# A change to a kernel

A Trainium2 kernel in raw Bass. Each change is traced through the code before it is run; then its result is given, and at the end why.

## The inputs

From the reference program:

~~~python
kernel_name = 'mk_xattn_seq_d1_seqx_r2_f32fa6'
~~~

The reference program's inputs, by name, type and shape:

~~~text
x: float32 [2, 2048, 640]
ctx_768: float32 [2, 128, 384]
L0_xattn_Wq: float32 [640, 640]
L0_xattn_Wk: float32 [384, 640]
L0_xattn_Wv: float32 [384, 640]
L0_xattn_Wq_ca: float32 [4, 640]
L0_xattn_Wk_ca: float32 [384, 640]
L0_xattn_Wv_ca: float32 [384, 640]
L0_xattn_Wout: float32 [640, 640]
L0_xattn_b_out: float32 [640]
~~~

## The kernel

This version passes the check below. Parts that the changes do not touch are left out, as marked.

~~~python
import numpy as np
import concourse.bass as bass
from concourse import mybir
from contextlib import ExitStack
F32, F32R = mybir.dt.float32, mybir.dt.float32r
ALU, ACT, AX = mybir.AluOpType, mybir.ActivationFunctionType, mybir.AxisListType
P = 128
B, S, H = 2, 2048, 640
NH, D = 8, 80
CAD = 384
NT = 4
NK = P - NT
SCALE = float(D) ** -0.5
TILES = S // P
KT = H // P
CT = CAD // P
SETS, R = 2, 4
# ... lines 18 to 20 left out
HALF = H // 2
CHUNKS = TILES // 2
ES = 2 * R
# ... lines 24 to 33 stand in the diff
    return [(i, c) for i in range(TILES)
# ... lines 35 to 40 stand in the diff
            return ctx.enter_context(nc.sbuf_tensor(name, shape, dt))
        def sem(name):
            return ctx.enter_context(nc.semaphore(name))
        ident = sb("ident", [P, P])
        one = sb("one", [P, 1])
# ... lines 46 to 53 stand in the diff
        xin = sb("xin", [P, 2, H])
        xb = sb("xb", [P, 4, R, D + 1])
# ... lines 56 to 62 left out
        with nc.sbuf_tensor("gk", [P, 4, P], F32R) as gk:
            pass
        p2x = sb("p2x", [P, TILES, NH, NT])
        with nc.sbuf_tensor("s2", [P, CT * NH, NT], F32) as s2, nc.sbuf_tensor("e2", [P, CT * NH, NT], F32) as e2:
            pass
        mpart = sb("mpart", [P, CHUNKS, CT * NH])
        mraw = sb("mraw", [P, CT, NH])
        caT = sb("caT", [P, B, CT, NT])
        rl = sb("rl", [P, CT, NH])
        m2 = sb("m2", [P, CT * NH])
        l2 = sb("l2", [P, CT * NH])
        r2 = sb("r2", [P, CT * NH])
        p2 = sb("p2", [P, CT, NH * NT])
        with nc.sbuf_tensor("ex", [P, TILES, NH, NK], F32) as ex:
# ... lines 77 to 106 stand in the diff
        def scores_of(u):
            return PS[:, 4 + 2 * u:6 + 2 * u, :]
# ... lines 109 to 111 left out
        def e_half(half):
            return half[:, 0:ES * CAD].rearrange("p (r n) -> p r n", r=ES)
        def xb_half(half):
# ... lines 115 to 122 stand in the diff
            return raws[:, :, n, half * R // 2:(half + 1) * R // 2, :]
        def nsum_of(h):
# ... lines 125 to 134 stand in the diff
        ctx_in_s, wkv_in_s, wq_in_s, wout_in_s = sem("ctx_loaded"), [sem("wk_loaded"), sem("wv_loaded")], [sem("wq_loaded0"), sem("wq_loaded1")], sem("wout_loaded")
        caT_made = sem("caT_made")
        ctxT_ps, ctxT_made, as_hi, as_made = sem("ctxT_ps"), sem("ctxT_made"), sem("as_hi"), sem("as_made")
        wqT_ps, wqT_made = sem("wqT_ps"), sem("wqT_made")
        kv_ps, kv_made = sem("kv_ps"), sem("kv_made")
        raw_ps, raw_made_a, raw_made_d = sem("raw_ps"), sem("raw_made_a"), sem("raw_made_d")
        mmh_made, mml_made, mmg_hi, mmg_made, wk2_made = sem("mmh_made"), sem("mml_made"), sem("mmg_hi"), sem("mmg_made"), sem("wk2_made")
        x_in = [sem("x_in0"), sem("x_in1")]
        xT_ps, xTh_made, xTl_made = sem("xT_ps"), sem("xTh_made"), sem("xTl_made")
# ... lines 144 to 150 stand in the diff
        xh_made, xl_made, ehi_made, elo_made, elo3_made = (sem("xh_made"), sem("xl_made"), sem("ehi_made"), sem("elo_made"),
                                                           sem("elo3_made"))
        rows_zero, aTs_zero = sem("rows_zero"), sem("aTs_zero")
        kept, reload_in, aTm_zero, aTm_ps, aTm_made = (sem("kept"), sem("reload_in"), sem("aTm_zero"), sem("aTm_ps"),
# ... lines 155 to 157 left out
        gk_made, sT_ps, e_made, pv_done, eh3_made = sem("gk_made"), sem("sT_ps"), sem("e_made"), sem("pv_done"), sem("eh3_made")
# ... lines 159 to 161 left out
        probs_made, pT_ps, pTh_made, pTl_made = sem("probs_made"), sem("pT_ps"), sem("pTh_made"), sem("pTl_made")
        out_ps, res_made = sem("out_ps"), sem("res_made")
        stored = [sem("stored0"), sem("stored1")]
        block = ctx.enter_context(nc.Block())
        x_rows = x.rearrange("b s n -> (b s) n")
        out_rows = out.rearrange("b s n -> (b s) n")
        @block.sync
        def _(sp):
            sp.dma_start(wqca_in[:, :], wqca).then_inc(stored[0], 16)
            for f in range(2):
                sp.dma_start(wq_in[:, :, f * HALF:(f + 1) * HALF], wq[:, f * HALF:(f + 1) * HALF].rearrange("(j p) n -> p j n", p=P))\
                    .then_inc(wq_in_s[f], 16)
# ... lines 174 to 184 stand in the diff
            load_x(0, 1, 1)
            for j in range(KT):
# ... lines 187 to 194 stand in the diff
                    for u in range(2):
                        sp.wait_ge(xT_ps, i + (b * TILES + u - 1))
                        load_x(b, i + u, u)
                for s in range(SETS):
# ... lines 199 to 205 left out
                    with sp.Fori(1, TILES // 4) as nkt:
                        kt = nkt * 4
                        for k in range(4):
                            sp.wait_ge(xl_made, kt + (b * 2 * TILES + s * TILES + k - 3))
                            load_xb(kt + k, k)
# ... lines 211 to 219 stand in the diff
                def store_and_load(steps):
                    with steps as ni:
# ... lines 222 to 232 left out
                for u in range(2):
                    store(TILES - 2 + u, u)
# ... lines 235 to 241 stand in the diff
            nc.gpsimd.memset(one[:, :], 1.0).then_inc(ident0, 1)
            nc.gpsimd.memset(ident[:, :], 0.0).then_inc(ident0, 1)
# ... lines 244 to 247 left out
            nc.gpsimd.affine_select(out=headmask[:, :, :], in_=headmask[:, :, :], compare_op=ALU.is_ge, fill=0.0, base=0,
                                    pattern=[[P, KT], [-D, NH]], channel_multiplier=1).then_inc(ident0, 1)
# ... lines 250 to 258 stand in the diff
                base = (CAD - 1) * P * i - (S - 1) * P * c
# ... lines 260 to 262 left out
            for n, (i, c) in enumerate(pairs):
                base = (CAD - 1) * P * i - (S - 1) * P * c
# ... lines 265 to 270 stand in the diff
                                            one[:, 0:1].broadcast_to([P, P]), ALU.mult).then_inc(gk_made, 1)
# ... lines 272 to 295 left out
                for s in range(SETS):
# ... lines 297 to 310 left out
                    with pool.Fori(1, TILES // 4 - 1) as nkt:
                        kt = nkt * 4
                        for k in range(4):
# ... lines 314 to 319 stand in the diff
                    nc.gpsimd.tensor_tensor(probs[:, u, :, 0:NK], ex[:, bass.ds(i, 1)].rearrange("p a h k -> p (a h) k"),
                                            rinv[:, bass.ds(i, 1), :].rearrange("p a h -> p (a h)").unsqueeze(2)
# ... lines 322 to 334 left out
        def _(act):
# ... lines 336 to 342 left out
            with act.Fori(0, B) as b:
# ... lines 344 to 357 left out
                def soft(i, u):
                    act.wait_ge(negmax_made, b * TILES + i + 1)
                    for h in range(NH):
                        last = nc.scalar.activation(
                            ex[:, bass.ds(i, 1), h, :].rearrange("p a k -> p (a k)"),
                            scores_of(u)[:, h // R, (h % R) * NK:(h % R + 1) * NK], ACT.Exp,
                            bias=negmax[:, u, h:h + 1], scale=SCALE, accum_out=sums[:, u, h:h + 1])
                    last.then_inc(exp_made, 1)
# ... lines 366 to 386 left out
                with act.Fori(1, TILES // 2 - 1) as ni:
                    i = ni * 2
                    for u in range(2):
                        xT(i + (u + 2), u)
                        soft(i + u, u)
# ... lines 392 to 402 stand in the diff
                    act.wait_ge(xb_in[k], b * 128 + (kt - k) * 4 + 16)
                    nc.scalar.activation(xb_half(mm_hi)[:, k, :], xb[:, k].rearrange("p r d -> p (r d)"), ACT.Copy)\
# ... lines 405 to 414 left out
                def key_exps(kt, k, next_x=True, sums_of=None):
                    for r in range(R):
# ... lines 417 to 420 left out
                        if sums_of is not None and r == (2, 0)[k]:
# ... lines 422 to 429 stand in the diff
                        key_exps(at + k, k, sums_of=(0 if s and k < 2 else None))
# ... lines 431 to 438 left out
                def hT(c):
# ... lines 440 to 483 stand in the diff
            nc.vector.memset(gs[:, :, :, 16:18], 1.0).then_inc(gs_set, 1)
            dve.wait_ge(ctxT_ps, 1)
            nc.vector.tensor_copy(ctxT[:, :, :, :].rearrange("p c b n -> p (c b n)"), flat(4)[:, 0:B * CAD]).then_inc(ctxT_made, 1)
            dve.wait_ge(ctxT_made, 1)
# ... lines 488 to 496 stand in the diff
            with dve.Fori(0, B) as b:
# ... lines 498 to 502 left out
                def mm_low(n):
                    dve.wait_ge(mmh_made, b * KT * SETS + n + 1)
                    nc.vector.tensor_tensor(mm(mm_lo)[:, n // 2, n % 2, 0:SW].rearrange("p (r k) -> p r k", r=R), raw[:, n, :, 0:NK],
                                            mm(mm_hi)[:, n // 2, n % 2, 0:SW].bitcast(F32).rearrange("p (r k) -> p r k", r=R),
                                            ALU.subtract).then_inc(mml_made, 1)
                def gs_half(u, s, lo):
# ... lines 509 to 523 stand in the diff
                        nc.vector.tensor_copy(gs_half(u, s, 0).bitcast(F32R), g_rep(u, s)).then_inc(gs_hi, 1)
                    dve.wait_ge(gs_hi, b * 2 * TILES + i * 2 + 2)
# ... lines 526 to 534 stand in the diff
                def inv(i, u):
# ... lines 536 to 552 left out
                dve.wait_ge(caT_made, 1)
                dve.wait_ge(gs_set, 4)
                def as_half(c, lo):
                    return as_[:, c, :, 0:16].rearrange("p h (a l t) -> p h a l t", a=2, l=2)[:, :, :, lo, :]
                def ca(c):
                    return caT[:, bass.ds(b, 1), c, :].rearrange("p a t -> p (a t)").unsqueeze(1).unsqueeze(1)\
                        .broadcast_to([P, NH, 2, NT])
                for c in range(CT):
                    nc.vector.tensor_copy(as_half(c, 0).bitcast(F32R), ca(c)).then_inc(as_hi, 1)
                dve.wait_ge(as_hi, (b + 1) * CT)
# ... lines 563 to 577 left out
# ... lines 578 to 589 stand in the diff
                nc.vector.tensor_reduce(mraw[:, :, :].rearrange("p c h -> p (c h)"), mpart[:, :, :].rearrange("p k n -> p n k"),
# ... lines 591 to 630 left out
                def value_rows(c):
                    at = (0, 2, 0)[c]
                    ps = PS[:, at:at + 2, 0:R * (D + 1)].rearrange("p s (r d) -> p s r d", r=R)
                    dve.wait_ge(nT_ps, b * CT + c + 1)
                    nc.vector.reciprocal(rl[:, c, :].rearrange("p (s r) -> p s r", s=SETS), ps[:, :, :, D]).then_inc(rl_made, 1)
                    dve.wait_ge(rl_made, b * CT + c + 1)
                    for s in range(SETS):
# ... lines 638 to 649 stand in the diff
                dve.wait_ge(m2_made, b + 1)
                nc.vector.tensor_tensor(s2[:, :, :], sc2, m2[:, :].unsqueeze(2).broadcast_to([P, CT * NH, NT]), ALU.subtract).then_inc(s2_made, 1)
# ... lines 652 to 655 left out
# ... lines 656 to 688 stand in the diff
            pe.wait_ge(stored[0], 16)
            pe.wait_ge(ident_made, 1)
            for j in range(KT):
                last = nc.tensor.transpose(PS[:, 0, j * NT:(j + 1) * NT], wqca_in[:, j * P:(j + 1) * P], ident[0:NT, 0:NT])
            last.then_inc(wca_ps, 1)
            pe.wait_ge(wca_made, 1)
            for h in range(NH):
# ... lines 696 to 699 left out
                for j in range(KT):
                    last = nc.tensor.transpose(flat(2 * (h % 2))[0:D, j * P:(j + 1) * P], wq_in[:, j, h * D:(h + 1) * D], ident[:, :])
                last.then_inc(wqT_ps, 1)
            pe.wait_ge(ctx_in_s, 16)
            for c in range(CT):
                for b in range(B):
                    last = nc.tensor.transpose(flat(4)[:, (c * B + b) * P:(c * B + b + 1) * P], ctx_tok[:, b, c * P:(c + 1) * P],
# ... lines 707 to 727 stand in the diff
                for r in range(R):
                    h = (n % 2) * R + r
# ... lines 730 to 736 stand in the diff
                def xT(i, u, first=False):
                    pe.wait_ge(x_in[u], b * TILES * 16 + (i - u) * 8 + 16)
# ... lines 739 to 805 left out
                with pe.Fori(1, TILES // 2 - 1) as ni:
                    i = ni * 2 + 1
                    for u in range(2):
# ... lines 809 to 830 stand in the diff
                    for c in range(CT):
# ... lines 832 to 887 left out
                def values_T(c):
                    pe.wait_ge(hs1_made, b * CT + c + 1)
                    for j in range(KT):
# ... lines 891 to 911 stand in the diff
                    for j in range(KT):
# ... lines 913 to 925 stand in the diff
                for n, (i, c) in enumerate(pairs):
                    last = mul(PS[:, p2x_bank(i), i * 32:(i + 1) * 32], sel[:, n, :], p2[:, c, :],
                               start=(n == 0 or pairs[n - 1][0] != i), stop=(n + 1 == len(pairs) or pairs[n + 1][0] != i))
                    if n + 1 == len(pairs) or (i, pairs[n + 1][0]) == (1, 2):
# ... lines 930 to 961 stand in the diff
# ... lines 962 to 973 left out
~~~

## The check

Each version is built for the chip and then run in the instruction-level simulator with its race detector on. The run must end, and the outputs must be finite and agree with the reference within bounds. A version can fail by a data race, a semaphore race, a deadlock, NaN or inf, wrong values, a read of memory that it has not written, or a refusal by the build. The simulator fills memory that was never written with NaN and refuses most reads of bytes that still belong to an earlier tile.

## Change 1, to the kernel above

~~~diff
--- before.py
+++ after.py
@@ -24,10 +24,14 @@
 AHEAD = 6
 UNITS = CT * NH // 2
 HALVES = (range(UNITS // 2), range(UNITS // 2, UNITS))
-VW_ORDER = [14, 15] + list(range(14))
+GROUPS = TILES // 2
+G2 = 2 * P
 RAW_AT = 2 * -(-KT * SETS * R * P // (2 * NH * NK))
-RELOADS = 16 * (1 + KT)
+RELOADS = 16 * KT
 MXB = CHUNKS * UNITS
+def head_pieces():
+    return [[(h, max(h * D, j * P) - j * P, min((h + 1) * D, (j + 1) * P) - j * P) for h in range(NH)
+             if h * D < (j + 1) * P and (h + 1) * D > j * P] for j in range(KT)]
 def gather_pairs():
     index = np.linspace(0, CAD - 1, S).astype(np.int64)
     assert (index == (np.arange(S) * (CAD - 1)) // (S - 1)).all()
@@ -35,6 +39,9 @@
             for c in range(index[i * P] // P, index[i * P + P - 1] // P + 1)]
 def build(nc, x, ctx_in, wq, wk, wv, wqca, wkca, wvca, wout, bout, out):
     pairs = gather_pairs()
+    pieces = head_pieces()
+    first_piece = [sum(len(pieces[k]) for k in range(j)) for j in range(KT + 1)]
+    NP = first_piece[KT]
     ctx = ExitStack()
     with ctx:
         def sb(name, shape, dt=F32):
@@ -46,8 +53,12 @@
         headmask = sb("headmask", [P, KT, NH])
         wca = sb("wca", [P, KT, NH, NT])
         sel = sb("sel", [P, len(pairs), P])
-        vT = sb("vT", [P, NH, P])
-        wh = sb("wh", [P, NH, H])
+        with nc.sbuf_tensor("wh", [P, NH, H], F32) as wh:
+            pass
+        wo_hi = sb("wo_hi", [P, KT, H], F32R)
+        with nc.sbuf_tensor("wo_in", [P, KT, H], F32) as wo_in:
+            pass
+        wo_lo = sb("wo_lo", [P, KT, H], F32R)
         mm_hi = sb("mm_hi", [P, KT * SETS * BANK], F32R)
         mm_lo = sb("mm_lo", [P, KT * SETS * BANK], F32R)
         wk2 = sb("wk2", [P, KT, NH, NT])
@@ -77,30 +88,33 @@
             pass
         with (nc.sbuf_tensor("wq_in", [P, KT, H], F32) as wq_in, nc.sbuf_tensor("wkv_in", [P, 4, CT, H], F32) as wkv_in,
               nc.sbuf_tensor("ctx_tok", [P, B, CAD], F32) as ctx_tok, nc.sbuf_tensor("ctxT", [P, CT, B, P], F32) as ctxT,
-              nc.sbuf_tensor("ones_row", [1, P], F32) as ones_row, nc.sbuf_tensor("wqca_in", [NT, H], F32) as wqca_in):
+              nc.sbuf_tensor("v_tok", [P, B, H], F32) as v_tok, nc.sbuf_tensor("v_ca", [B * NT, H], F32) as v_ca,
+              nc.sbuf_tensor("wqca_in", [NT, H], F32) as wqca_in):
             pass
         with nc.sbuf_tensor("raws", [P, B, KT * SETS, R, P], F32) as raws:
             raw, raw_next = raws[:, 0], raws[:, 1]
         reserve_ex = sb("reserve_ex", [P, TILES * NH * NK])
-        with nc.sbuf_tensor("hs1", [P, CT, NH, D], F32) as hs1:
+        with (nc.sbuf_tensor("res", [P, 2, H], F32) as res, nc.sbuf_tensor("v_in", [P, H], F32) as v_in,
+              nc.sbuf_tensor("bias", [P, H], F32) as bias):
             pass
         xT_hi = sb("xT_hi", [P, 2, KT, P], F32R)
         xT_lo = sb("xT_lo", [P, 2, KT, P], F32R)
-        with nc.sbuf_tensor("kT", [P, NH, B, P], F32) as kT, nc.sbuf_tensor("vT_next", [D, NH, P], F32) as vT_next:
+        with nc.sbuf_tensor("kT", [P, NH, B, P], F32) as kT:
             pass
         with nc.sbuf_tensor("gT", [P, SETS, S], F32R) as gT:
             with nc.sbuf_tensor("aTm", [P, R, CAD], F32R) as aTm:
                 pass
             with nc.sbuf_tensor("e", [P, ES, CAD], F32) as e:
                 pass
+            with nc.sbuf_tensor("hs1", [P, CT, NH, D], F32) as hs1:
+                pass
         with nc.sbuf_tensor("ns0", [D + 1, R, CAD], F32) as ns0, nc.sbuf_tensor("ns1", [D + 1, R, CAD], F32) as ns1:
             pass
         with nc.sbuf_tensor("hs1T", [P, CT, KT, P], F32) as hs1T:
             pass
         probs = sb("probs", [P, 2, NH, P])
-        pT_hi = sb("pT_hi", [P, 2, NH, P], F32R)
-        pT_lo = sb("pT_lo", [P, 2, NH, P], F32R)
-        res = sb("res", [P, 2, H])
+        pT_hi = sb("pT_hi", [P, NH, 2, P], F32R)
+        pT_lo = sb("pT_lo", [P, NH, 2, P], F32R)
         PS = ctx.enter_context(nc.psum_tensor("PS", [P, 8, BANK], F32))
         def flat(first, banks=2):
             return PS[:, first:first + banks, :].rearrange("p b n -> p (b n)")
@@ -115,8 +129,10 @@
             return half[:, ES * CAD:ES * CAD + 4 * R * (D + 1)].rearrange("p (k n) -> p k n", k=4)
         def mm(half):
             return half[:, :].rearrange("p (k s n) -> p k s n", k=KT, s=SETS)
-        def vw(half):
-            return half[:, :].rearrange("p (h f n) -> p h f n", h=NH, f=2)
+        def vp(half):
+            return half[:, 0:NP * P].rearrange("p (k n) -> p k n", k=NP)
+        def oT(half):
+            return half[:, NP * P:NP * P + KT * G2].rearrange("p (j n) -> p j n", j=KT)
         def raw_ps_of(n, half):
             return PS[:, 2 * (n % 4) + half, :].rearrange("p (r b k) -> p b r k", r=R // 2, b=B)
         def raw_to(n, half):
@@ -125,10 +141,8 @@
             return (ns0, ns1)[h // R][:, h % R, :]
         def p2x_bank(i):
             return 2 if i < 2 else 5
-        def vw_bank(n):
-            return (4 if VW_ORDER.index(n) < 2 else 6) + n % 2
         raw_kept = nc.dram_tensor("raw_kept", (P, KT * SETS, R, P), F32, kind="Internal").ap()
-        vT_kept = nc.dram_tensor("vT_kept", (D, NH, P), F32, kind="Internal").ap()
+        v_kept = nc.dram_tensor("v_kept", (B, P, H), F32, kind="Internal").ap()
         sel_made, mask_made, gs_set = sem("sel_made"), sem("mask_made"), sem("gs_set")
         ident0, ident_made = sem("ident0"), sem("ident_made")
         wca_ps, wca_made = sem("wca_ps"), sem("wca_made")
@@ -144,7 +158,10 @@
         sc_ps, top_made, negmax_made, exp_made = sem("sc_ps"), sem("top_made"), sem("negmax_made"), sem("exp_made")
         gs_hi, gs_made, gT_ps, gT_made = sem("gs_hi"), sem("gs_made"), sem("gT_ps"), sem("gT_made")
         rinv_made = sem("rinv_made")
-        vw_ps, vwh_made, vwl_made = sem("vw_ps"), sem("vwh_made"), sem("vwl_made")
+        v_ps, v_made, v_saved, v_loaded, bias_in = sem("v_ps"), sem("v_made"), sem("v_saved"), sem("v_loaded"), sem("bias_in")
+        wo_hi_made, wo_made, vp_zero, vph_made, vpl_made = (sem("wo_hi_made"), sem("wo_made"), sem("vp_zero"), sem("vph_made"),
+                                                            sem("vpl_made"))
+        oT_ps, oTh_made, oTl_made, xbias = sem("oT_ps"), sem("oTh_made"), sem("oTl_made"), sem("xbias")
         aT_ps, aT_made = sem("aT_ps"), sem("aT_made")
         mx_ps, mx_made, asm_hi, asm_made = sem("mx_ps"), sem("mx_made"), sem("asm_hi"), sem("asm_made")
         xb_in = [sem(f"xb_in{k}") for k in range(4)]
@@ -174,11 +191,6 @@
             sp.dma_start(ctx_tok[:, :, :], ctx_in.rearrange("b t n -> t b n")).then_inc(ctx_in_s, 16)
             for w, ready in ((wk, 0), (wkca, 1), (wv, 2), (wvca, 3)):
                 sp.dma_start(wkv_in[:, ready], w.rearrange("(c p) n -> p c n", p=P)).then_inc(wkv_in_s[ready // 2], 16)
-            sp.wait_ge(mask_made, 3)
-            sp.wait_ge(rows_zero, 3)
-            sp.dma_start(vT[D:D + 1, 0, :], ones_row[:, :]).then_inc(stored[1], 16)
-            sp.wait_ge(kv_made, 2 * NH)
-            sp.dma_start(vT_kept, vT_next[:, :, :]).then_inc(reload_in, 16)
             def load_x(b, i, u):
                 sp.dma_start(xin[:, u, :], x_rows[bass.ds(i * P + b * S, P), :]).then_inc(x_in[u], 16)
             load_x(0, 0, 0)
@@ -187,8 +199,11 @@
                 sp.wait_ge(raw_made_a, (j + 1) * SETS)
                 sp.wait_ge(raw_made_d, (j + 1) * SETS)
                 sp.dma_start(raw_kept[:, j * SETS:(j + 1) * SETS], raw_next[:, j * SETS:(j + 1) * SETS]).then_inc(kept, 16)
-            sp.dma_start(wh[0:D, :, :], wout.rearrange("(h d) n -> d h n", d=D)).then_inc(wout_in_s, 16)
-            sp.dma_start(wh[D:D + 1, 0, :], bout.rearrange("(a n) -> a n", a=1)).then_inc(wout_in_s, 16)
+            sp.dma_start(wo_in[:, :, :], wout.rearrange("(j p) n -> p j n", p=P)).then_inc(wout_in_s, 16)
+            sp.wait_ge(v_made, 3)
+            sp.dma_start(v_kept[:, 0:NK].rearrange("b k n -> k b n"), v_tok[0:NK, :, :]).then_inc(v_saved, 16)
+            for b in range(B):
+                sp.dma_start(v_kept[b, NK:P], v_ca[b * NT:(b + 1) * NT, :]).then_inc(v_saved, 16)
             for b in range(B):
                 with sp.Fori(1, TILES // 2) as ni:
                     i = ni * 2
@@ -211,9 +226,10 @@
                 sp.wait_ge(xT_ps, (b + 1) * TILES)
                 load_x(b, 0, 0)
                 load_x(b, 1, 1)
-                if b + 1 < B:
-                    sp.wait_ge(vw_ps, (b + 1) * 2 * NH)
-                    sp.dma_start(vT[0:D], vT_kept).then_inc(reload_in, 16)
+                sp.wait_ge(sc_ps, (b + 1) * TILES)
+                sp.wait_ge(v_saved, 48)
+                sp.dma_start(v_in[:, :], v_kept[b]).then_inc(v_loaded, 16)
+                sp.dma_start(bias[:, :], bout.partition_broadcast(P)).then_inc(bias_in, 16)
                 def store(i, u):
                     sp.wait_ge(res_made, i + (b * TILES + 2))
                     sp.dma_start(out_rows[bass.ds(i * P + b * S, P), :], res[:, u, :]).then_inc(stored[u], 16)
@@ -235,7 +251,7 @@
                     if b + 1 < B:
                         load_x(b + 1, u, u)
             for u in range(2):
-                sp.wait_ge(stored[u], 16 + B * TILES // 2 * 16)
+                sp.wait_ge(stored[u], (1 - u) * 16 + B * TILES // 2 * 16)
             sp.wait_ge(kept, KT * 16)
         @block.gpsimd
         def _(pool):
@@ -250,9 +266,6 @@
             pool.wait_ge(ident0, 4)
             nc.gpsimd.affine_select(out=headmask[:, :, :], in_=headmask[:, :, :], compare_op=ALU.is_gt, fill=0.0, base=D,
                                     pattern=[[-P, KT], [D, NH]], channel_multiplier=-1).then_inc(mask_made, 1)
-            nc.gpsimd.memset(ones_row[:, :], 1.0).then_inc(mask_made, 1)
-            pool.wait_ge(mask_made, 2)
-            nc.gpsimd.memset(ones_row[:, NK:P], 0.0).then_inc(mask_made, 1)
             nc.gpsimd.memset(sel[:, :, :], 1.0).then_inc(sel_made, 1)
             pool.wait_ge(sel_made, 1)
             for n, (i, c) in enumerate(pairs):
@@ -265,6 +278,12 @@
                 nc.gpsimd.affine_select(out=sel[:, n, :], in_=sel[:, n, :], compare_op=ALU.is_gt, fill=0.0,
                                         base=(S - 1) - base, pattern=[[-(CAD - 1), P]],
                                         channel_multiplier=S - 1).then_inc(sel_made, 1)
+            pool.wait_ge(wout_in_s, 16)
+            for j in range(KT):
+                nc.gpsimd.tensor_tensor(wo_hi[:, j, :], wo_in[:, j, :], one[:, 0:1].broadcast_to([P, H]), ALU.mult).then_inc(wo_hi_made, 1)
+            for j in range(KT):
+                pool.wait_ge(wo_hi_made, j + 1)
+                nc.gpsimd.tensor_tensor(wo_lo[:, j, :], wo_in[:, j, :], wo_hi[:, j, :].bitcast(F32), ALU.subtract).then_inc(wo_made, 1)
             with pool.Fori(0, B) as b:
                 def key_stack(s, kt, k):
                     nc.gpsimd.tensor_tensor(gk[:, k, :], gT[:, s, bass.ds(kt * P, P)].bitcast(F32),
@@ -314,6 +333,14 @@
                             step(kt, k)
                     for k in range(4):
                         step(TILES - 4, k, last=True)
+                pool.wait_ge(pv_done, (b + 1) * 128)
+                for half in (mm_hi, mm_lo):
+                    nc.gpsimd.memset(vp(half).bitcast(F32), 0.0).then_inc(vp_zero, 1)
+                for j in range(KT):
+                    for k, (h, c0, c1) in enumerate(pieces[j]):
+                        pool.wait_ge(vph_made, b * NP + first_piece[j] + k + 1)
+                        nc.gpsimd.tensor_tensor(vp(mm_lo)[:, first_piece[j] + k, c0:c1], v_in[:, j * P + c0:j * P + c1],
+                                                vp(mm_hi)[:, first_piece[j] + k, c0:c1].bitcast(F32), ALU.subtract).then_inc(vpl_made, 1)
                 pool.wait_ge(rinv_made, (b + 1) * TILES)
                 pool.wait_ge(s2_ps, b + 1)
                 def normalise(i, u, p2x_part=None):
@@ -392,11 +419,6 @@
                         g(i + u)
                 soft(TILES - 2, 0)
                 g(TILES - 2)
-                def vw_high(*ns):
-                    for n in ns:
-                        act.wait_ge(vw_ps, b * 2 * NH + VW_ORDER.index(n) + 1)
-                        nc.scalar.activation(vw(mm_hi)[:, n // 2, n % 2, :], PS[:, vw_bank(n), 0:HALF], ACT.Copy).then_inc(vwh_made, 1)
-                vw_high(14, 15)
                 g(TILES - 1)
                 soft(TILES - 1, 1)
                 def x_high(kt, k):
@@ -422,8 +444,6 @@
                             take_sums(sums_of, (0, 2)[k])
                     nc.scalar.activation(e_half(mm_hi)[:, k % 2 * R + R - 1, :], PS[:, 3 + R, 0:CAD], ACT.Exp, scale=SCALE)\
                         .then_inc(eh3_made, 1)
-                for u in range(2):
-                    act.wait_ge(stored[u], b * TILES // 2 * 16 + 16)
                 for s in range(SETS):
                     at = s * TILES
                     for k in range(4):
@@ -440,44 +460,58 @@
                     act.wait_ge(hT_ps, b * CT + c + 1)
                     nc.scalar.activation(hs1T[:, c].rearrange("p k n -> p (k n)"), flat((4, 2, 4)[c])[:, 0:H],
                                          ACT.Copy).then_inc(hT_made, 1)
-                vw_high(0, 1, 2, 3)
+                def v_high(j):
+                    for k, (h, c0, c1) in enumerate(pieces[j]):
+                        nc.scalar.activation(vp(mm_hi)[:, first_piece[j] + k, c0:c1], v_in[:, j * P + c0:j * P + c1], ACT.Copy)\
+                            .then_inc(vph_made, 1)
+                act.wait_ge(v_loaded, b * 16 + 16)
+                act.wait_ge(vp_zero, b * 2 + 2)
+                v_high(0)
                 hT(0)
-                vw_high(4, 5)
+                v_high(1)
                 hT(1)
-                vw_high(6, 7)
+                v_high(2)
                 hT(2)
-                vw_high(8, 9)
+                v_high(3)
+                v_high(4)
                 act.wait_ge(s2_made, b + 1)
                 nc.scalar.activation(e2[:, :, :], s2[:, :, :], ACT.Exp, scale=SCALE).then_inc(e2_made, 1)
-                vw_high(10, 11)
-                def pT(i, u, ring=True):
+                def pT(i, u, g):
                     act.wait_ge(pT_ps, b * TILES + i + 1)
-                    if ring:
-                        act.wait_ge(out_ps, b * TILES + i + (-1))
-                    nc.scalar.activation(pT_hi[:, u].rearrange("p h n -> p (h n)"), flat(2 * u), ACT.Copy).then_inc(pTh_made, 1)
-                pT(0, 0, False)
-                vw_high(12, 13)
-                pT(1, 1, False)
-                with act.Fori(1, TILES // 2) as ni:
-                    i = ni * 2
-                    for u in range(2):
-                        pT(i + u, u)
+                    act.wait_ge(oT_ps, b * GROUPS * KT + g * KT)
+                    nc.scalar.activation(pT_hi[:, :, u, :], flat(0).rearrange("p (h n) -> p h n", h=NH), ACT.Copy).then_inc(pTh_made, 1)
+                def oT_high(g, first=False):
+                    if not first:
+                        act.wait_ge(out_ps, b * TILES + g * 2)
+                    for j in range(KT):
+                        act.wait_ge(oT_ps, b * GROUPS * KT + g * KT + (j + 1))
+                        nc.scalar.activation(oT(mm_hi)[:, j, :], PS[:, 2 + j % 2, 0:G2], ACT.Copy).then_inc(oTh_made, 1)
+                pT(0, 0, 0)
+                pT(1, 1, 0)
+                oT_high(0, True)
+                pT(2, 0, 1)
+                pT(3, 1, 1)
+                with act.Fori(1, GROUPS - 1) as g:
+                    oT_high(g)
+                    pT(g * 2 + 2, 0, g + 1)
+                    pT(g * 2 + 3, 1, g + 1)
+                oT_high(GROUPS - 1)
         @block.vector
         def _(dve):
             nc.vector.memset(gs[:, :, :, :], 0.0).then_inc(gs_set, 1)
             nc.vector.memset(wh[64:P], 0.0).then_inc(rows_zero, 1)
             dve.wait_ge(wca_ps, 1)
-            dve.wait_ge(mask_made, 3)
+            dve.wait_ge(mask_made, 1)
             for j in range(KT):
                 last = nc.vector.tensor_tensor(wca[:, j], PS[:, 0, j * NT:(j + 1) * NT].unsqueeze(1).broadcast_to([P, NH, NT]),
                                                headmask[:, j, :].unsqueeze(2).broadcast_to([P, NH, NT]), ALU.mult)
             last.then_inc(wca_made, 1)
-            for rows in (kT, vT):
-                nc.vector.memset(rows[64:P], 0.0).then_inc(rows_zero, 1)
+            nc.vector.memset(kT[64:P], 0.0).then_inc(rows_zero, 1)
             nc.vector.memset(as_[:, :, :, :], 0.0).then_inc(gs_set, 1)
             nc.vector.memset(xb[:, :, :, :], 1.0).then_inc(gs_set, 1)
             nc.vector.memset(aTs[:, :, :, :].bitcast(F32), 0.0).then_inc(aTs_zero, 1)
-            nc.vector.memset(res[:, :, :], 0.0).then_inc(res_made, 1)
+            nc.vector.memset(mpart[:, :, :], 0.0).then_inc(res_made, 1)
+            dve.wait_ge(res_made, 1)
             nc.vector.memset(mpart[:, :, :], 0.0).then_inc(mx_made, 1)
             nc.vector.memset(mraw[:, :, :], 0.0).then_inc(mx_made, 1)
             dve.wait_ge(gs_set, 1)
@@ -488,9 +522,12 @@
             nc.vector.tensor_copy(caT[:, :, :, :], ctxT[:, :, :, NK:P].rearrange("p c b t -> p b c t")).then_inc(caT_made, 1)
             for h in range(NH):
                 dve.wait_ge(kv_ps, h + 1)
-                nc.vector.tensor_copy(kT[0:D, h].rearrange("p b n -> p (b n)"), PS[0:D, 4 + h % 4, 0:B * P])
-                for b, to in enumerate((vT, vT_next)):
-                    nc.vector.tensor_copy(to[0:D, h], PS[0:D, 4 + h % 4, (B + b) * P:(B + b + 1) * P]).then_inc(kv_made, 1)
+                nc.vector.tensor_copy(kT[0:D, h].rearrange("p b n -> p (b n)"), PS[0:D, 4 + h % 4, 0:B * P]).then_inc(kv_made, 1)
+            for b in range(B):
+                dve.wait_ge(v_ps, b + 1)
+                nc.vector.tensor_copy(v_tok[:, b].rearrange("p (f n) -> p f n", f=2), PS[:, 2 * b:2 * b + 2, 0:HALF]).then_inc(v_made, 1)
+            dve.wait_ge(v_ps, B + 1)
+            nc.vector.tensor_copy(v_ca[:, :].rearrange("p (f n) -> p f n", f=2), PS[0:B * NT, 4:6, 0:HALF]).then_inc(v_made, 1)
             for n in range(KT * SETS):
                 dve.wait_ge(raw_ps, n + 1)
                 nc.vector.tensor_copy(raw_to(n, 1), raw_ps_of(n, 1)).then_inc(raw_made_d, 1)
@@ -509,15 +546,14 @@
                     return gs[:, u, s * R:(s + 1) * R, 8 * lo:8 * lo + 8].rearrange("p r (a t) -> p r a t", a=2)
                 def g_rep(u, s):
                     return g_of(u)[:, s].unsqueeze(2).broadcast_to([P, R, 2, NT])
-                def soft(i, u, first=False, between=None):
+                def soft(i, u, first=False):
                     dve.wait_ge(sc_ps, b * TILES + i + 1)
                     def maxima():
                         if not first:
                             dve.wait_ge(exp_made, b * TILES + i + (-1))
                         nc.vector.tensor_reduce(top[:, u, :].rearrange("p (s r) -> p s r", s=SETS), scores_of(u)[:, :, 0:SW].rearrange("p s (r k) -> p s r k", r=R),
                                                 AX.X, ALU.max).then_inc(top_made, 1)
-                    if between is None:
-                        maxima()
+                    maxima()
                     if not first:
                         dve.wait_ge(gT_ps, b * TILES + i + (-1))
                     for s in range(SETS):
@@ -526,9 +562,6 @@
                     for s in range(SETS):
                         last = nc.vector.tensor_tensor(gs_half(u, s, 1).bitcast(F32R), g_rep(u, s), gs_half(u, s, 0), ALU.subtract)
                     last.then_inc(gs_made, 1)
-                    if between is not None:
-                        between()
-                        maxima()
                     dve.wait_ge(top_made, b * TILES + i + 1)
                     dve.wait_ge(gs_made, b * TILES + i + 1)
                     nc.vector.tensor_scalar(negmax[:, u, :], top[:, u, :], -SCALE, None, ALU.mult).then_inc(negmax_made, 1)
@@ -578,12 +611,7 @@
                 soft(TILES - 2, 0)
                 units(CHUNKS - 2, range(UNITS))
                 inv(TILES - 2, 0)
-                def vw_low(*ns):
-                    for n in ns:
-                        dve.wait_ge(vwh_made, b * 2 * NH + VW_ORDER.index(n) + 1)
-                        nc.vector.tensor_tensor(vw(mm_lo)[:, n // 2, n % 2, :], PS[:, vw_bank(n), 0:HALF],
-                                                vw(mm_hi)[:, n // 2, n % 2, :].bitcast(F32), ALU.subtract).then_inc(vwl_made, 1)
-                soft(TILES - 1, 1, between=lambda: vw_low(14, 15))
+                soft(TILES - 1, 1)
                 units(CHUNKS - 1, range(UNITS), 4)
                 inv(TILES - 1, 1)
                 dve.wait_ge(mx_made, (b + 1) * MXB + 2)
@@ -638,12 +666,9 @@
                         last = nc.vector.tensor_tensor(hs1[:, c, s * R:(s + 1) * R, :], ps[:, s, :, 0:D],
                                                        rl[:, c, s * R:(s + 1) * R].unsqueeze(2).broadcast_to([P, R, D]), ALU.mult)
                     last.then_inc(hs1_made, 1)
-                vw_low(0, 1)
                 value_rows(0)
                 value_rows(1)
-                vw_low(2, 3)
                 value_rows(2)
-                vw_low(4, 5, 6, 7, 8, 9)
                 dve.wait_ge(s2_ps, b + 1)
                 sc2 = PS[:, 0, 0:CT * NH * NT].rearrange("p (g t) -> p g t", t=NT)
                 nc.vector.tensor_reduce(m2[:, :], sc2, AX.X, ALU.max).then_inc(m2_made, 1)
@@ -656,33 +681,46 @@
                 dve.wait_ge(r2_made, b + 1)
                 nc.vector.tensor_tensor(p2[:, :, :].rearrange("p c (h t) -> p (c h) t", t=NT), e2[:, :, :],
                                         r2[:, :].unsqueeze(2).broadcast_to([P, CT * NH, NT]), ALU.mult).then_inc(p2_made, 1)
-                vw_low(10, 11)
                 def pT(i, u):
                     dve.wait_ge(pTh_made, b * TILES + i + 1)
-                    nc.vector.tensor_tensor(pT_lo[:, u].rearrange("p h n -> p (h n)"), flat(2 * u),
-                                            pT_hi[:, u].bitcast(F32).rearrange("p h n -> p (h n)"), ALU.subtract).then_inc(pTl_made, 1)
+                    nc.vector.tensor_tensor(pT_lo[:, :, u, :], flat(0).rearrange("p (h n) -> p h n", h=NH),
+                                            pT_hi[:, :, u, :].bitcast(F32), ALU.subtract).then_inc(pTl_made, 1)
                 def take_p2x(n, i0, i1):
                     dve.wait_ge(p2x_ps, 2 * b + n + 1)
                     nc.vector.tensor_copy(p2x[:, i0:i1].rearrange("p i h t -> p (i h t)"), PS[:, p2x_bank(i0), i0 * 32:i1 * 32])\
                         .then_inc(p2x_made, 1)
-                take_p2x(0, 0, 2)
+                def oT_low(g):
+                    for j in range(KT):
+                        dve.wait_ge(oTh_made, b * GROUPS * KT + g * KT + (j + 1))
+                        nc.vector.tensor_tensor(oT(mm_lo)[:, j, :], PS[:, 2 + j % 2, 0:G2], oT(mm_hi)[:, j, :].bitcast(F32),
+                                                ALU.subtract).then_inc(oTl_made, 1)
+                def add_bias(i, u):
+                    dve.wait_ge(x_in[u], b * TILES * 16 + (TILES // 2 + 1) * 16 + (i - u) * 8)
+                    nc.vector.tensor_tensor(xin[:, u, :], xin[:, u, :], bias[:, :], ALU.add).then_inc(xbias, 1)
                 def add_x(i, u):
                     dve.wait_ge(out_ps, b * TILES + i + 1)
-                    dve.wait_ge(x_in[u], b * TILES * 16 + (TILES // 2 + 1) * 16 + (i - u) * 8)
-                    dve.wait_ge(stored[u], 16 + b * (TILES // 2) * 16 + (i - u) * 8)
+                    dve.wait_ge(xbias, b * TILES + i + 1)
+                    dve.wait_ge(stored[u], (1 - u) * 16 + b * (TILES // 2) * 16 + (i - u) * 8)
                     nc.vector.tensor_tensor(res[:, u, :].rearrange("p (f n) -> p f n", f=2), PS[:, 4 + 2 * u:6 + 2 * u, 0:HALF],
                                             xin[:, u, :].rearrange("p (f n) -> p f n", f=2), ALU.add).then_inc(res_made, 1)
+                def group(g, last=False):
+                    oT_low(g)
+                    if not last:
+                        pT(g * 2 + 2, 0)
+                    add_bias(g * 2, 0)
+                    add_x(g * 2, 0)
+                    if not last:
+                        pT(g * 2 + 3, 1)
+                    add_bias(g * 2 + 1, 1)
+                    add_x(g * 2 + 1, 1)
+                take_p2x(0, 0, 2)
                 pT(0, 0)
                 take_p2x(1, 2, TILES)
-                vw_low(12, 13)
-                with dve.Fori(0, TILES // 2 - 1) as ni:
-                    i = ni * 2
-                    for u in range(2):
-                        pT(i + (u + 1), 1 - u)
-                        add_x(i + u, u)
-                pT(TILES - 1, 1)
-                add_x(TILES - 2, 0)
-                add_x(TILES - 1, 1)
+                pT(1, 1)
+                dve.wait_ge(bias_in, b * 16 + 16)
+                with dve.Fori(0, GROUPS - 1) as g:
+                    group(g)
+                group(GROUPS - 1, True)
         @block.tensor
         def _(pe):
             mul = nc.tensor.matmul
@@ -707,21 +745,34 @@
                                                ident[:, :])
             last.then_inc(ctxT_ps, 1)
             pe.wait_ge(ctxT_made, 1)
+            pe.wait_ge(wkv_in_s[0], 32)
             for h in range(NH):
                 if h >= 4:
-                    pe.wait_ge(kv_made, 2 * (h - 3))
-                for a in range(2):
-                    pe.wait_ge(wkv_in_s[a], 32)
-                    ps = PS[0:D, 4 + h % 4, a * B * P:(a + 1) * B * P].rearrange("p (b n) -> p b n", b=B)
-                    for w, t0, t1 in ((2 * a, 0, NK), (2 * a + 1, NK, P)):
-                        for c in range(CT):
-                            last = mul(ps[:, :, t0:t1], wkv_in[:, w, c, h * D:(h + 1) * D], ctxT[:, c, :, t0:t1],
-                                       start=(c == 0), stop=(c == CT - 1))
+                    pe.wait_ge(kv_made, h - 3)
+                ps = PS[0:D, 4 + h % 4, 0:B * P].rearrange("p (b n) -> p b n", b=B)
+                for w, t0, t1 in ((0, 0, NK), (1, NK, P)):
+                    for c in range(CT):
+                        last = mul(ps[:, :, t0:t1], wkv_in[:, w, c, h * D:(h + 1) * D], ctxT[:, c, :, t0:t1],
+                                   start=(c == 0), stop=(c == CT - 1))
                 last.then_inc(kv_ps, 1)
+            pe.wait_ge(wkv_in_s[1], 32)
             pe.wait_ge(wqT_made, NH)
+            for b in range(B):
+                for c in range(CT):
+                    for f in range(2):
+                        last = mul(PS[0:NK, 2 * b + f, 0:HALF], ctxT[:, c, b, 0:NK], wkv_in[:, 2, c, f * HALF:(f + 1) * HALF],
+                                   start=(c == 0), stop=(c == CT - 1))
+                last.then_inc(v_ps, 1)
+            pe.wait_ge(kv_made, NH)
+            pe.wait_ge(caT_made, 1)
+            for c in range(CT):
+                for f in range(2):
+                    last = mul(PS[0:B * NT, 4 + f, 0:HALF], caT[:, :, c, :], wkv_in[:, 3, c, f * HALF:(f + 1) * HALF],
+                               start=(c == 0), stop=(c == CT - 1))
+            last.then_inc(v_ps, 1)
             for n in range(KT * SETS):
-                if n < 2:
-                    pe.wait_ge(kv_made, 2 * R * (n + 1))
+                if n < 3:
+                    pe.wait_ge(v_made, n + 1)
                 if n >= 4:
                     pe.wait_ge(raw_made_a, n - 3)
                     pe.wait_ge(raw_made_d, n - 3)
@@ -730,7 +781,6 @@
                     last = mul(flat(2 * (n % 4))[:, r * B * P:(r + 1) * B * P], wh[:, h, (n // 2) * P:(n // 2 + 1) * P],
                                kT[:, h].rearrange("p b n -> p (b n)"), start=True, stop=True)
                 last.then_inc(raw_ps, 1)
-            pe.wait_ge(stored[1], 16)
             pe.wait_ge(raw_made_a, KT * SETS - 1)
             pe.wait_ge(raw_made_d, KT * SETS - 1)
             with pe.Fori(0, B) as b:
@@ -809,22 +859,10 @@
                         step(i + u, 1 - u, chunk=ni + (-1), pairs=HALVES[u])
                 pe.wait_ge(gT_made, (b + 1) * TILES - 2)
                 step(TILES - 1, 1, next_x=False, chunk=CHUNKS - 2, pairs=range(UNITS), spaced=2)
-                def vw_product(*ns):
-                    for n in ns:
-                        h, f = n // 2, n % 2
-                        if VW_ORDER.index(n) >= 2:
-                            pe.wait_ge(vwl_made, b * 2 * NH + VW_ORDER.index(n) - 1)
-                        mul(PS[:, vw_bank(n), 0:HALF], vT[:, h, :], wh[:, h, f * HALF:(f + 1) * HALF],
-                            start=True, stop=True).then_inc(vw_ps, 1)
-                pe.wait_ge(wout_in_s, 32)
-                pe.wait_ge(reload_in, 16 + b * RELOADS)
                 pe.wait_ge(exp_made, (b + 1) * TILES - 1)
-                vw_product(14, 15)
                 g_stack(TILES - 1, 1)
                 pe.wait_ge(gT_made, (b + 1) * TILES)
                 for p in range(UNITS):
-                    if p == 2:
-                        pe.wait_ge(vwl_made, b * 2 * NH + 2)
                     pair_scores(CHUNKS - 1, p, 4)
                 pe.wait_ge(asm_made, b + 1)
                 for s in range(SETS):
@@ -891,21 +929,16 @@
                         last = nc.tensor.transpose(flat((4, 2, 4)[c])[:, j * P:(j + 1) * P],
                                                    hs1[:, c].rearrange("p h d -> p (h d)")[:, j * P:(j + 1) * P], ident[:, :])
                     last.then_inc(hT_ps, 1)
-                vw_product(0, 1)
                 pe.wait_ge(nsa_made, (b + 1) * R)
                 pe.wait_ge(nsd_made, (b + 1) * R)
                 sums_T(0)
                 sums_T(1)
-                vw_product(2, 3)
                 pe.wait_ge(hs1_made, b * CT + 1)
                 sums_T(2)
                 values_T(0)
-                vw_product(4, 5)
                 values_T(1)
-                vw_product(6, 7)
                 pe.wait_ge(hT_made, b * CT + 1)
                 values_T(2)
-                vw_product(8, 9)
                 pe.wait_ge(wk2_made, b + 1)
                 for c in range(CT):
                     pe.wait_ge(hT_made, b * CT + c + 1)
@@ -913,13 +946,12 @@
                         last = mul(PS[:, 0, c * 32:(c + 1) * 32], hs1T[:, c, j, :], wk2[:, j].rearrange("p h t -> p (h t)"),
                                    start=(j == 0), stop=(j == KT - 1))
                 last.then_inc(s2_ps, 1)
-                vw_product(10, 11)
                 def pT(i, u, first=False):
                     pe.wait_ge(probs_made, b * TILES + i + 1)
                     if not first:
-                        pe.wait_ge(pTl_made, b * TILES + i + (-1))
+                        pe.wait_ge(pTl_made, b * TILES + i)
                     for h in range(NH):
-                        last = nc.tensor.transpose(flat(2 * u)[:, h * P:(h + 1) * P], probs[:, u, h, :], ident[:, :])
+                        last = nc.tensor.transpose(flat(0)[:, h * P:(h + 1) * P], probs[:, u, h, :], ident[:, :])
                     last.then_inc(pT_ps, 1)
                 pe.wait_ge(sel_made, 1 + 2 * len(pairs))
                 pe.wait_ge(p2_made, b + 1)
@@ -930,32 +962,45 @@
                         last.then_inc(p2x_ps, 1)
                     if (i, pairs[min(n + 1, len(pairs) - 1)][0]) == (4, 5):
                         pT(0, 0, True)
-                def output(i, u, first=False):
-                    pe.wait_ge(pTl_made, b * TILES + i + 1)
+                def heads_T(g, first=False):
+                    pe.wait_ge(pTl_made, b * TILES + g * 2 + 2)
+                    for j in range(KT):
+                        if not (first and j < 2):
+                            pe.wait_ge(oTl_made, b * GROUPS * KT + g * KT + (j - 1))
+                        for n, (vv, pp) in enumerate(((mm_hi, pT_hi), (mm_lo, pT_hi), (mm_hi, pT_lo))):
+                            for k, (h, c0, c1) in enumerate(pieces[j]):
+                                last = mul(PS[:, 2 + j % 2, 0:G2], vp(vv)[:, first_piece[j] + k, :],
+                                           pp[:, h].rearrange("p u n -> p (u n)"),
+                                           start=(n == 0 and k == 0), stop=(n == 2 and k + 1 == len(pieces[j])))
+                        last.then_inc(oT_ps, 1)
+                def output(g, u, first=False):
                     if not first:
-                        pe.wait_ge(res_made, 1 + b * TILES + i + (-1))
-                    for h in range(NH):
-                        if first and i == 0:
-                            pe.wait_ge(vwl_made, b * 2 * NH + max(VW_ORDER.index(2 * k + 1) + 1 for k in range(h + 1)))
-                        for n, (l, rr) in enumerate(((pT_hi, mm_hi), (pT_hi, mm_lo), (pT_lo, mm_hi))):
+                        pe.wait_ge(res_made, 1 + b * TILES + g * 2 + (u - 1))
+                    for j in range(KT):
+                        pe.wait_ge(oTl_made, b * GROUPS * KT + g * KT + (j + 1))
+                        for n, (l, rr) in enumerate(((mm_hi, wo_hi), (mm_hi, wo_lo), (mm_lo, wo_hi))):
                             for f in range(2):
-                                last = mul(PS[:, 4 + 2 * u + f, 0:HALF], l[:, u, h, :], vw(rr)[:, h, f, :],
-                                           start=(h == 0 and n == 0), stop=(h == NH - 1 and n == 2))
+                                last = mul(PS[:, 4 + 2 * u + f, 0:HALF], oT(l)[:, j, u * P:(u + 1) * P], rr[:, j, f * HALF:(f + 1) * HALF],
+                                           start=(j == 0 and n == 0), stop=(j == KT - 1 and n == 2))
                     last.then_inc(out_ps, 1)
-                vw_product(12, 13)
                 pe.wait_ge(p2x_made, 2 * b + 2)
-                pT(1, 1, True)
+                pT(1, 1)
+                pe.wait_ge(vpl_made, (b + 1) * NP)
+                heads_T(0, True)
+                pT(2, 0)
+                pe.wait_ge(wo_made, KT)
                 output(0, 0, True)
-                pT(2, 0)
-                output(1, 1, True)
-                with pe.Fori(1, TILES // 2 - 1) as ni:
-                    i = ni * 2
-                    for u in range(2):
-                        pT(i + (u + 1), 1 - u)
-                        output(i + u, u)
-                pT(TILES - 1, 1)
-                output(TILES - 2, 0)
-                output(TILES - 1, 1)
+                pT(3, 1)
+                output(0, 1, True)
+                with pe.Fori(1, GROUPS - 1) as g:
+                    heads_T(g)
+                    pT(g * 2 + 2, 0)
+                    output(g, 0)
+                    pT(g * 2 + 3, 1)
+                    output(g, 1)
+                heads_T(GROUPS - 1)
+                output(GROUPS - 1, 0)
+                output(GROUPS - 1, 1)
 _INS = ['x', 'ctx_768', 'L0_xattn_Wq', 'L0_xattn_Wk', 'L0_xattn_Wv', 'L0_xattn_Wq_ca', 'L0_xattn_Wk_ca', 'L0_xattn_Wv_ca',
         'L0_xattn_Wout', 'L0_xattn_b_out']
 def kernel(**inputs):
~~~

### Trace

1. The diff, hunk by hunk.
 - Constants: `head_pieces`, `GROUPS` = 8, `G2` = 256; `RELOADS` drops from 96 to 80.
 - SBUF: `vT` is removed and `wh` becomes a released tensor under `wo_hi` and `wo_in`/`wo_lo`. `v_tok` and `v_ca` go inside the `ex` space. `res`, `v_in` and `bias` go over `xT_hi`/`xT_lo`, and `hs1` goes over `gT`.
 - Views: `vp` and `oT` replace `vw`.
 - SP: it saves `v_kept`, then loads `v_in` and `bias`. The `stored[1]` offset is removed.
 - Pool: it splits `wo`, zeroes `vp` and writes the low pieces.
 - ACT: `v_high`, `pT`, `oT_high`; its `stored` wait is removed.
 - DVE: it copies V out of PSUM and gains `oT_low` and `add_bias`.
 - PE: V products go to banks 0-5, `heads_T` to banks 2-3, `output` to banks 4-7.

2. Pieces, with D=80.
 - j=0: h0 0:80, h1 80:128.
 - j=1: h1 0:32, h2 32:112, h3 112:128.
 - j=2: h3 0:64, h4 64:128.
 - j=3: h4 0:16, h5 16:96, h6 96:128.
 - j=4: h6 0:48, h7 48:128.
 NP = 12. `vp` takes 1536 columns and `oT` 1280, so 2816 of 5120. Each piece's matmul writes 128 output rows with zeros outside its own head, and the two or three pieces add up in PSUM. Numerically this closes.

3. Weights overlay. `wh` is 20480 bytes, `wo_hi` covers 0..12800, and `wo_in`/`wo_lo` cover 12800..25600. Can the load hit `wh` while PE reads it? SP issues it only after `raw_made_a` and `raw_made_d` reach 10, so every raw product is done. `wo_lo[:, j]` sits exactly on `wo_in[:, j]` and is subtracted in place after `wo_hi_made` j+1. Closed.

4. The `ex` space is 63488 bytes: `wq_in` 0..12800, `wkv_in` ..43520, `ctx_tok` ..46592, `ctxT` ..49664, `v_tok` ..54784, `v_ca` ..57344, `wqca_in` ..59904. It fits. `raws` (0..40960) overwrites `wkv_in`, but only after `raw_ps`, which follows the V products on PE; the Trainium skill ("TensorE: Matmul & The Clock Gate") has matmuls completing in program order. Closed.

5. Who writes what the V copy reads? PE writes `PS[0:NK, 2 * b + f, 0:HALF]`, with NK = 124, so partitions 0..123. DVE then runs `nc.vector.tensor_copy(v_tok[:, b]..., PS[:, 2 * b:2 * b + 2, 0:HALF])`, which covers all 128 partitions. Partitions 124..127 of banks 0..3, columns 0:320, are read as well. Were they written earlier?
 - Bank 0: the `wca` transposes write `PS[:, 0, j * NT:(j + 1) * NT]`, columns 0..19 only.
 - Banks 0-3: the `wq` transposes write `flat(2*(h%2))[0:D, ...]`, partitions 0..79.
 - The ctx transposes use `flat(4)`, and the kT products use banks 4-7 at rows 0:D.
 Four lines at the head of the `wq` loop are left out. Everything printed leaves partitions 124..127 of banks 1-3, and of bank 0 past column 19, without a writer. The raw products that fill whole banks come after `v_made`. The Trainium skill's PSUM page says that a matmul leaves the inactive partitions' data untouched, so M=124 does not fill rows 124..127.

6. Does that read matter? The save takes `v_tok[0:NK, :, :]`, and the last four rows of `v_kept` come from `v_ca`, so the stale rows never reach the result. Still, the DVE instruction itself reads never-written PSUM, which the simulator holds as NaN. The neighbouring copies bound their rows (`PS[0:D, ...]`, `PS[0:B * NT, 4:6, ...]`); this one does not. It happens for b=0 on every schedule, in the prologue.

7. Save against overwrite. SP reads `v_tok` by DMA, incrementing `v_saved`. ACT's `soft(12)` writes `ex` bytes 47616..51584, on top of `v_tok`. The new semaphore `v_saved` is waited on only by SP, after `sc_ps` reaches 16(b+1). The chain to ACT (x load, PE, DVE, ACT) contains no `v_saved` wait. Later x loads share the queue, but the Trainium skill's DMA page says that completion is not FIFO per issuing engine. The pair is unordered, a possible race.

8. `res` over `xT_hi`. The store of tile 14 or 15 of b=0 reads `res` by DMA. For b=1, ACT writes `xT_hi` after `x_in` and `xT_ps`. The printed ACT wait on `stored` is deleted. SP issues `load_x(b + 1, u, u)` after the store without waiting for it. The start of ACT's b loop is left out, so this is likely unordered rather than proved.

9. `heads_T` ring. At g=1, j=0, bank 2 was last used by j=4 of g=0, yet the wait is `oTl_made` ≥ 5-1 = 4. Is one count missing? `output(0, 0)` already waited for 5 on the same queue before `heads_T(1)`. Closed. At j=1 the wait is 5, and bank 3 was last used by j=3. Closed.

10. Progress of the output stage.
 - PE: `pT(0)`, `pT(1)`, `heads_T(0)`, `pT(2)`, `output(0,0)`, `pT(3)`, `output(0,1)`, `heads_T(1)`.
 - ACT: pT0, pT1, `oT_high(0)`, pT2, pT3, then `oT_high(1)` on `out_ps` 2.
 - DVE: `oT_low(0)`, pT2, add 0, pT3, add 1.
 Each need is met by an earlier item. `pT_hi` reuse waits `oT_ps` (g+1)*5, when `heads_T(g)` is done. In the last trip, g=7, no pT follows. `stored[1]` now starts at 0, matching `(1 - u) * 16`. No cycle in the printed lines.

11. `vp` zeroing waits `pv_done` (b+1)*128, and ACT waits `vp_zero` 2b+2 and `v_loaded`. Pool's low pieces wait `vph_made`, and PE waits `vpl_made` 12(b+1). `v_in` is loaded after all scores, so the `xT_lo` reads are over. The p2x bank 2 copy is finished by `p2x_made` 2b+2. Closed.

12. `reload_in` has lost its initial 16 and its vT 16. The remaining waits on it are left out, so it cannot be settled here.

13. Weighing. The copy in step 5 comes first in time and is certain in the printed lines: it touches four PSUM partitions with no writer. The overlay races in steps 7 and 8 come later and depend on how DMA order is judged. The forecast is a refusal for reading unwritten memory at the first `v_tok` copy, with a data race as the next candidate.

Verdict before the run: it reads memory that it has not written, or goes out of bounds (chance of passing: 14 in 100).

### Result

The version was refused by the build.

~~~text
AssertionError: matmul: the stationary operand (lhsT) lowers to [[24, 128], [12, 2], [1, 4]], which must be a [K, M] pattern with exactly one free dimension (got 3 dims including the partition dim); slice or rearrange lhsT so its free dims merge (the compiler back end: "RHS AP can only have one free dimension")
  line 1016, in kernel: build(nc, *args)
  line 724, in build: @block.tensor
  line 770, in _: last = mul(PS[0:B * NT, 4 + f, 0:HALF], caT[:, :, c, :], wkv_in[:, 3, c, f * HALF:(f + 1) * HALF],
~~~

## Trying a fix

The stationary operand `caT[:, :, c, :]` lowers to [[24, 128], [12, 2], [1, 4]]. `caT` is [P, B, CT, NT], so a partition row holds 2*3*4 = 24 elements, and for one `c` the two batches lie CT*NT = 12 apart, each with NT = 4 elements. Two free dims that do not abut cannot merge, and lhsT may have only one. Change 1 added this product. A repair must put the batches of one `c` side by side. Swapping two dims of `caT` does it without extra space or an extra copy; its printed writer and reader follow. No other printed lhsT has the slip. Separately, step 5's copy still reads rows 124..127, which the NK-row products do not write, so it is bounded too.

~~~diff
--- before.py
+++ after.py
@@ -79,5 +79,5 @@
         mpart = sb("mpart", [P, CHUNKS, CT * NH])
         mraw = sb("mraw", [P, CT, NH])
-        caT = sb("caT", [P, B, CT, NT])
+        caT = sb("caT", [P, CT, B, NT])
         rl = sb("rl", [P, CT, NH])
         m2 = sb("m2", [P, CT * NH])
@@ -520,5 +520,5 @@
             nc.vector.tensor_copy(ctxT[:, :, :, :].rearrange("p c b n -> p (c b n)"), flat(4)[:, 0:B * CAD]).then_inc(ctxT_made, 1)
             dve.wait_ge(ctxT_made, 1)
-            nc.vector.tensor_copy(caT[:, :, :, :], ctxT[:, :, :, NK:P].rearrange("p c b t -> p b c t")).then_inc(caT_made, 1)
+            nc.vector.tensor_copy(caT[:, :, :, :], ctxT[:, :, :, NK:P]).then_inc(caT_made, 1)
             for h in range(NH):
                 dve.wait_ge(kv_ps, h + 1)
@@ -526,5 +526,5 @@
             for b in range(B):
                 dve.wait_ge(v_ps, b + 1)
-                nc.vector.tensor_copy(v_tok[:, b].rearrange("p (f n) -> p f n", f=2), PS[:, 2 * b:2 * b + 2, 0:HALF]).then_inc(v_made, 1)
+                nc.vector.tensor_copy(v_tok[0:NK, b].rearrange("p (f n) -> p f n", f=2), PS[0:NK, 2 * b:2 * b + 2, 0:HALF]).then_inc(v_made, 1)
             dve.wait_ge(v_ps, B + 1)
             nc.vector.tensor_copy(v_ca[:, :].rearrange("p (f n) -> p f n", f=2), PS[0:B * NT, 4:6, 0:HALF]).then_inc(v_made, 1)
@@ -589,5 +589,5 @@
                     return as_[:, c, :, 0:16].rearrange("p h (a l t) -> p h a l t", a=2, l=2)[:, :, :, lo, :]
                 def ca(c):
-                    return caT[:, bass.ds(b, 1), c, :].rearrange("p a t -> p (a t)").unsqueeze(1).unsqueeze(1)\
+                    return caT[:, c, bass.ds(b, 1), :].rearrange("p a t -> p (a t)").unsqueeze(1).unsqueeze(1)\
                         .broadcast_to([P, NH, 2, NT])
                 for c in range(CT):
@@ -768,5 +768,5 @@
             for c in range(CT):
                 for f in range(2):
-                    last = mul(PS[0:B * NT, 4 + f, 0:HALF], caT[:, :, c, :], wkv_in[:, 3, c, f * HALF:(f + 1) * HALF],
+                    last = mul(PS[0:B * NT, 4 + f, 0:HALF], caT[:, c].rearrange("p b t -> p (b t)"), wkv_in[:, 3, c, f * HALF:(f + 1) * HALF],
                                start=(c == 0), stop=(c == CT - 1))
             last.then_inc(v_ps, 1)
~~~

For each `c` the operand becomes [[24, 128], [1, 8]], and its eight columns keep the order b * NT + t that the `v_ca` saves expect. `caT` keeps its 96 bytes and no count changes. The bounded copy still covers the rows that are saved. A left-out line that indexes `caT` in the old order would give wrong values or a refusal; `ca` is likely the only other reader. Steps 7 and 8 look ordered by later SP loads across the rings. A pass is more likely than not. Chance of passing: 66 in 100.

The patched version deadlocked.

~~~text
DeadlockException: Deadlock detected!
simulate(): machine quiescent with 17 timeline(s) still parked — deadlock:
  Core 0: ACT waits for SP, SP waits for PE, PE waits for ACT.
  The program has branches, so an instruction said to be still to come may never run.
  Core 0: ACT is stuck at I-1312 (EventSemaphore, just before kernel.py:383): reload_in (Sem176) is 0 and must be >= 16. SP I-293 (DMACopy, kernel.py:247) would add 16, but comes 63 instructions after I-5792, where SP is stuck; 4 more instructions would add to it
~~~

### A second try, on top of the first

The first refusal is gone: the build passes and the run reaches the batch loop. A fault that it hid shows now, the one step 12 left open. ACT waits for `reload_in` >= 16, likely in left-out lines of its batch loop before `soft`. `reload_in` is 0, because change 1 removed the `vT_kept` save, its first 16. The five increments still to come likely reload raw for the second batch; SP reaches them only after PE, and PE waits for ACT. Before the change the second batch had 16 + 16 + 5 * 16 = 112, which is 16 + `RELOADS` with 96. With `RELOADS` at 80 the likely need is 96, but only 80 arrive. A repair must supply 16 before the loop. The `v_tok` save, issued there, can supply them.

~~~diff
--- before.py
+++ after.py
@@ -202,5 +202,5 @@
             sp.dma_start(wo_in[:, :, :], wout.rearrange("(j p) n -> p j n", p=P)).then_inc(wout_in_s, 16)
             sp.wait_ge(v_made, 3)
-            sp.dma_start(v_kept[:, 0:NK].rearrange("b k n -> k b n"), v_tok[0:NK, :, :]).then_inc(v_saved, 16)
+            sp.dma_start(v_kept[:, 0:NK].rearrange("b k n -> k b n"), v_tok[0:NK, :, :]).then_inc(reload_in, 16)
             for b in range(B):
                 sp.dma_start(v_kept[b, NK:P], v_ca[b * NT:(b + 1) * NT, :]).then_inc(v_saved, 16)
@@ -228,5 +228,6 @@
                 load_x(b, 1, 1)
                 sp.wait_ge(sc_ps, (b + 1) * TILES)
-                sp.wait_ge(v_saved, 48)
+                sp.wait_ge(reload_in, 16)
+                sp.wait_ge(v_saved, 32)
                 sp.dma_start(v_in[:, :], v_kept[b]).then_inc(v_loaded, 16)
                 sp.dma_start(bias[:, :], bout.partition_broadcast(P)).then_inc(bias_in, 16)
~~~

The save needs only `v_made` 3 and the raw copies before it on SP, so it does not depend on ACT's batch loop. The count is 16 for the first batch and 16 + 80 = 96 for the second. SP still waits for all three saves before it loads `v_in`. ACT's `ex` writes also come after the `v_tok` read, which answers step 7. The left-out threshold is inferred, and the output stage has not yet run, so a later fault may still show. Chance of passing: 67 in 100.

The patched version passed the check.

The run confirms that `caT[:, c]` is accepted and that moving 16 counts to `reload_in` ends the deadlock; it was not run on a chip. The patch cures both faults for the check. The message gives the left-out wait's threshold in the first batch, 16; its growth by `RELOADS` was inferred. ACT likely now waits for the `v_tok` save, order that the rings already gave; dropping 16 from each left-out wait that asks for it would likely also serve, so a repair need not supply 16, as the second try says it must. Nor must the batches of one `c` lie side by side, as the first try says: one product per batch also gives lhsT a single free dimension. The `0:NK` bound, never run alone, is not proven needed.

## Why change 1 failed

The rule comes from the build: lhsT must lower to exactly one free dimension, after those that can merge have merged. Before the change the printed reader of `caT`, `ca(c)`, took one batch for a DVE copy, and the V products used `ctxT` as the moving operand, so the rule did not meet `caT`.

The second fault has its own rule: a wait for at least a count passes only if the increments that can run before it reach that count. A removed DMA takes its share along, and the left-out wait still asked for it. The `vT_kept` save had supplied that share before the batch loop.

On a chip. The build refuses this version, so no program exists and nothing reaches a chip.

The trace in hindsight. Step 4 ordered the V products and step 5 looked at their output rows, but no step visited the operand `caT[:, :, c, :]`. Its declaration already showed two free dimensions that cannot merge.

Step 12 saw that `reload_in` had lost its initial 16 and left the matter open; the second run showed it to be a real fault. Step 10 found no cycle in the output stage, but the cycle closed earlier. Comparing the 16 lost before the loop with the printed wait `pe.wait_ge(reload_in, 16 + b * RELOADS)`, which the change removed, would have raised the suspicion.

Step 5's read of partitions 124 to 127 was not tested alone, since the first patch bounded the copy with `0:NK`. Step 13 ranked it first, although a build refusal precedes any simulated read.

Step 1 wrongly put `hs1` over `gT`. Its allocation stands inside the `with` of `gT`, so `hs1` lies behind `gT`, in the space that `aTm` and `e` also use.

Steps 7 and 8 wrongly took the overlays for possible or likely races. Within one ring a later packet's write comes after an earlier packet's read, and `load_x`, over 128 partitions on the same SP queue, reaches all 16 engines. ACT's writes follow the full `x_in` count, so those reads are over by then. The patched version passed with step 8's lines untouched, which agrees.

To carry over. When a change makes a matmul's stationary operand from a slice of a tensor with several free dimensions, write out its step and count pairs and check that they merge into one, before studying memory contents. When a change removes an instruction that increments a semaphore, recount each wait on that semaphore, and treat a wait out of sight as open.
